# Moving the half-window shift of the value tiles (vB to vS) from the SP queue to the Activation queue

A Trainium2 kernel in raw Bass, reviewed for correctness before it was run.

## The reference

~~~python
import numpy as np
import jax
import jax.numpy as jnp
def _softmax(x, axis=-1):
    return jax.nn.softmax(x, axis=axis)
def _gelu(x):
    return jax.nn.gelu(x, approximate=True)
def _silu(x):
    return jax.nn.silu(x)
def _sigmoid(x):
    return jax.nn.sigmoid(x)
def _layernorm(x, axis=-1, eps=1e-05):
    m = jnp.mean(x, axis=axis, keepdims=True)
    v = jnp.var(x, axis=axis, keepdims=True)
    return (x - m) / jnp.sqrt(v + eps)
def _scatter_add(tgt, idx, src, axis=0):
    return tgt.at[idx].add(src)
def _segment_sum(src, seg, n):
    return jax.ops.segment_sum(src, seg, n)
kernel_name = 'mk_prb_d1_jaxref_r8_59ca1d'
def setup_inputs(seed: int=0):
    np.random.seed(seed)
    _w = jnp.asarray
    def _L0_attn_setup():
        import jax, jax.numpy as jnp
        import numpy as np
        B, T, D = (4, 128, 128)
        H, KVH = (16, 4)
        HD = D // H
        DFF = 512
        WINDOW = 32
        EPS = 1e-05
        def _layernorm(x, g, b):
            mu = jnp.mean(x, axis=-1, keepdims=True)
            var = jnp.mean(jnp.square(x - mu), axis=-1, keepdims=True)
            return (x - mu) * jax.lax.rsqrt(var + EPS) * g + b
        def _rope(x):
            half = HD // 2
            theta = 1.0 / 10000.0 ** (jnp.arange(half, dtype=jnp.float32) / half)
            pos = jnp.arange(x.shape[2], dtype=jnp.float32)
            freqs = jnp.outer(pos, theta)
            cos_f, sin_f = (jnp.cos(freqs), jnp.sin(freqs))
            x1, x2 = (x[..., :half], x[..., half:])
            return jnp.concatenate([x1 * cos_f - x2 * sin_f, x2 * cos_f + x1 * sin_f], axis=-1)
        key = jax.random.key(seed)
        ks = jax.random.split(key, 16)
        s = 0.02
        d = {'x': jax.random.normal(ks[0], (B, T, D), dtype=jnp.float32), 'Wq': jax.random.normal(ks[1], (D, H * HD), dtype=jnp.float32) * s, 'bq': jnp.zeros((H * HD,), jnp.float32), 'Wk': jax.random.normal(ks[2], (D, KVH * HD), dtype=jnp.float32) * s, 'bk': jnp.zeros((KVH * HD,), jnp.float32), 'Wv': jax.random.normal(ks[3], (D, KVH * HD), dtype=jnp.float32) * s, 'bv': jnp.zeros((KVH * HD,), jnp.float32), 'Wo': jax.random.normal(ks[4], (D, D), dtype=jnp.float32) * s, 'bo': jnp.zeros((D,), jnp.float32), 'g1': jnp.ones((D,), jnp.float32), 'b1': jnp.zeros((D,), jnp.float32), 'Wf1': jax.random.normal(ks[5], (D, DFF), dtype=jnp.float32) * s, 'bf1': jnp.zeros((DFF,), jnp.float32), 'Wf2': jax.random.normal(ks[6], (DFF, D), dtype=jnp.float32) * s, 'bf2': jnp.zeros((D,), jnp.float32), 'g2': jnp.ones((D,), jnp.float32), 'b2': jnp.zeros((D,), jnp.float32)}
        return d
    _L0_attn_in = _L0_attn_setup()
    def _L0_ffn_setup():
        import jax, jax.numpy as jnp
        import numpy as np
        DIM = 128
        DEPTH = 2
        HEADS = 8
        DIM_HEAD = 64
        WINDOW = 64
        INNER = HEADS * DIM_HEAD
        HID = int(DIM * 4 * 2 / 3)
        B, N = (2, 1024)
        QK_SCALE = 8.0
        def shift_token(t):
            t1, t2 = jnp.split(t, 2, axis=-1)
            t2 = jnp.pad(t2, ((0, 0), (1, 0), (0, 0)))[:, :-1]
            return jnp.concatenate([t1, t2], axis=-1)
        def l2norm(t):
            return t / jnp.clip(jnp.linalg.norm(t, axis=-1, keepdims=True), 1e-12)
        def rotate_half(x):
            x1, x2 = jnp.split(x, 2, axis=-1)
            return jnp.concatenate([-x2, x1], axis=-1)
        def rotary_xpos(q, k):
            n = q.shape[-2]
            half_idx = jnp.arange(0, DIM_HEAD, 2, dtype=jnp.float32)
            inv_freq = 1.0 / 10000.0 ** (half_idx / DIM_HEAD)
            t = jnp.arange(n, dtype=jnp.float32)
            freqs = t[:, None] * inv_freq[None, :]
            freqs = jnp.concatenate([freqs, freqs], axis=-1)
            base = (half_idx + 0.4 * DIM_HEAD) / (1.4 * DIM_HEAD)
            power = (t - n // 2) / float(WINDOW // 2)
            scale = base[None, :] ** power[:, None]
            scale = jnp.concatenate([scale, scale], axis=-1)
            cos, sin = (jnp.cos(freqs), jnp.sin(freqs))
            q = q * cos * scale + rotate_half(q) * sin * scale
            k = k * cos / scale + rotate_half(k) * sin / scale
            return (q, k)
        def local_attention(q, k, v):
            b, h, n, d = q.shape
            w = n // WINDOW
            bq = q.reshape(b, h, w, WINDOW, d) * QK_SCALE
            bk = k.reshape(b, h, w, WINDOW, d)
            bv = v.reshape(b, h, w, WINDOW, d)
            def look_around(t):
                p = jnp.pad(t, ((0, 0), (0, 0), (1, 0), (0, 0), (0, 0)))
                return jnp.concatenate([p[:, :, :w], p[:, :, 1:]], axis=3)
            bk, bv = (look_around(bk), look_around(bv))
            bt = jnp.arange(n).reshape(w, WINDOW)
            btp = jnp.pad(bt, ((1, 0), (0, 0)), constant_values=-1)
            btk = jnp.concatenate([btp[:w], btp[1:]], axis=1)
            sim = jnp.einsum('bhwid,bhwjd->bhwij', bq, bk)
            i = bt[:, :, None]
            j = btk[:, None, :]
            mask = (i < j) | (i > j + WINDOW) | (j == -1)
            sim = jnp.where(mask, -jnp.finfo(sim.dtype).max, sim)
            attn = jax.nn.softmax(sim, axis=-1)
            out = jnp.einsum('bhwij,bhwjd->bhwid', attn, bv)
            return out.reshape(b, h, n, d)
        def _layer(x, wqkv, qs, ksc, wo, lg, lb, w1, b1, w2, b2):
            b, n, _ = x.shape
            h = shift_token(x)
            qkv = h @ wqkv
            q, k, v = jnp.split(qkv, 3, axis=-1)
            to_heads = lambda t: t.reshape(b, n, HEADS, DIM_HEAD).transpose(0, 2, 1, 3)
            q, k, v = (to_heads(q), to_heads(k), to_heads(v))
            q = l2norm(q) * qs
            k = l2norm(k) * ksc
            q, k = rotary_xpos(q, k)
            o = local_attention(q, k, v)
            o = o.transpose(0, 2, 1, 3).reshape(b, n, INNER)
            x = x + o @ wo
            h = shift_token(x)
            mu = h.mean(-1, keepdims=True)
            var = h.var(-1, keepdims=True)
            h = (h - mu) / jnp.sqrt(var + 1e-05) * lg + lb
            h = h @ w1 + b1
            a, g = jnp.split(h, 2, axis=-1)
            h = a * jax.nn.gelu(g, approximate=False)
            x = x + h @ w2 + b2
            return x
        key = jax.random.key(seed)
        ks = jax.random.split(key, 6)
        return {'x': jax.random.normal(ks[0], (B, N, DIM), jnp.float32), 'wqkv': jax.random.normal(ks[1], (DEPTH, DIM, 3 * INNER), jnp.float32) * 0.02, 'q_scale': jnp.ones((DEPTH, DIM_HEAD), jnp.float32), 'k_scale': jnp.ones((DEPTH, DIM_HEAD), jnp.float32), 'wo': jax.random.normal(ks[2], (DEPTH, INNER, DIM), jnp.float32) * 0.02, 'ln_g': jnp.ones((DEPTH, DIM), jnp.float32), 'ln_b': jnp.zeros((DEPTH, DIM), jnp.float32), 'w1': jax.random.normal(ks[3], (DEPTH, DIM, 2 * HID), jnp.float32) * 0.02, 'b1': jnp.zeros((DEPTH, 2 * HID), jnp.float32), 'w2': jax.random.normal(ks[4], (DEPTH, HID, DIM), jnp.float32) * 0.02, 'b2': jnp.zeros((DEPTH, DIM), jnp.float32)}
    _L0_ffn_in = _L0_ffn_setup()
    _d = {'L0_attn_x': _L0_attn_in['x'], 'L0_attn_Wq': _L0_attn_in['Wq'], 'L0_attn_bq': _L0_attn_in['bq'], 'L0_attn_Wk': _L0_attn_in['Wk'], 'L0_attn_bk': _L0_attn_in['bk'], 'L0_attn_Wv': _L0_attn_in['Wv'], 'L0_attn_bv': _L0_attn_in['bv'], 'L0_attn_Wo': _L0_attn_in['Wo'], 'L0_attn_bo': _L0_attn_in['bo'], 'L0_attn_g1': _L0_attn_in['g1'], 'L0_attn_b1': _L0_attn_in['b1'], 'L0_attn_Wf1': _L0_attn_in['Wf1'], 'L0_attn_bf1': _L0_attn_in['bf1'], 'L0_attn_Wf2': _L0_attn_in['Wf2'], 'L0_attn_bf2': _L0_attn_in['bf2'], 'L0_attn_g2': _L0_attn_in['g2'], 'L0_attn_b2': _L0_attn_in['b2'], 'L0_ffn_wqkv': _L0_ffn_in['wqkv'], 'L0_ffn_q_scale': _L0_ffn_in['q_scale'], 'L0_ffn_k_scale': _L0_ffn_in['k_scale'], 'L0_ffn_wo': _L0_ffn_in['wo'], 'L0_ffn_ln_g': _L0_ffn_in['ln_g'], 'L0_ffn_ln_b': _L0_ffn_in['ln_b'], 'L0_ffn_w1': _L0_ffn_in['w1'], 'L0_ffn_b1': _L0_ffn_in['b1'], 'L0_ffn_w2': _L0_ffn_in['w2'], 'L0_ffn_b2': _L0_ffn_in['b2']}
    _x0 = _d['L0_attn_x']
    _d['L0_attn_x'] = jax.random.normal(jax.random.fold_in(jax.random.key(seed), 1), (4, 1024, 128), dtype=_x0.dtype)
    del _x0
    return _d
def reference(L0_attn_x, L0_attn_Wq, L0_attn_bq, L0_attn_Wk, L0_attn_bk, L0_attn_Wv, L0_attn_bv, L0_attn_Wo, L0_attn_bo, L0_attn_g1, L0_attn_b1, L0_attn_Wf1, L0_attn_bf1, L0_attn_Wf2, L0_attn_bf2, L0_attn_g2, L0_attn_b2, L0_ffn_wqkv, L0_ffn_q_scale, L0_ffn_k_scale, L0_ffn_wo, L0_ffn_ln_g, L0_ffn_ln_b, L0_ffn_w1, L0_ffn_b1, L0_ffn_w2, L0_ffn_b2):
    def _L0_attn_ref(x, Wq, bq, Wk, bk, Wv, bv, Wo, bo, g1, b1, Wf1, bf1, Wf2, bf2, g2, b2):
        import jax, jax.numpy as jnp
        import numpy as np
        B, T, D = (4, 128, 128)
        H, KVH = (16, 4)
        HD = D // H
        DFF = 512
        WINDOW = 32
        EPS = 1e-05
        def _layernorm(x, g, b):
            mu = jnp.mean(x, axis=-1, keepdims=True)
            var = jnp.mean(jnp.square(x - mu), axis=-1, keepdims=True)
            return (x - mu) * jax.lax.rsqrt(var + EPS) * g + b
        def _rope(x):
            half = HD // 2
            theta = 1.0 / 10000.0 ** (jnp.arange(half, dtype=jnp.float32) / half)
            pos = jnp.arange(x.shape[2], dtype=jnp.float32)
            freqs = jnp.outer(pos, theta)
            cos_f, sin_f = (jnp.cos(freqs), jnp.sin(freqs))
            x1, x2 = (x[..., :half], x[..., half:])
            return jnp.concatenate([x1 * cos_f - x2 * sin_f, x2 * cos_f + x1 * sin_f], axis=-1)
        Bt, Tt, _ = x.shape
        h = _layernorm(x, g1, b1)
        q = (h @ Wq + bq).reshape(Bt, Tt, H, HD).transpose(0, 2, 1, 3)
        k = (h @ Wk + bk).reshape(Bt, Tt, KVH, HD).transpose(0, 2, 1, 3)
        v = (h @ Wv + bv).reshape(Bt, Tt, KVH, HD).transpose(0, 2, 1, 3)
        group = H // KVH
        k = jnp.repeat(k, group, axis=1)
        v = jnp.repeat(v, group, axis=1)
        q, k = (_rope(q), _rope(k))
        scores = jnp.einsum('bhqd,bhkd->bhqk', q, k) / jnp.sqrt(jnp.float32(HD))
        row = jnp.arange(Tt)[:, None]
        col = jnp.arange(Tt)[None, :]
        valid = (col <= row) & (row - col < WINDOW)
        scores = jnp.where(valid, scores, jnp.float32(-1000000000.0))
        attn = jax.nn.softmax(scores, axis=-1)
        out = jnp.einsum('bhqk,bhkd->bhqd', attn, v)
        out = out.transpose(0, 2, 1, 3).reshape(Bt, Tt, D)
        x = x + (out @ Wo + bo)
        h2 = _layernorm(x, g2, b2)
        ff = jax.nn.gelu(h2 @ Wf1 + bf1, approximate=False) @ Wf2 + bf2
        return x + ff
    def _L0_ffn_ref(x, wqkv, q_scale, k_scale, wo, ln_g, ln_b, w1, b1, w2, b2):
        import jax, jax.numpy as jnp
        import numpy as np
        DIM = 128
        DEPTH = 2
        HEADS = 8
        DIM_HEAD = 64
        WINDOW = 64
        INNER = HEADS * DIM_HEAD
        HID = int(DIM * 4 * 2 / 3)
        B, N = (2, 1024)
        QK_SCALE = 8.0
        def shift_token(t):
            t1, t2 = jnp.split(t, 2, axis=-1)
            t2 = jnp.pad(t2, ((0, 0), (1, 0), (0, 0)))[:, :-1]
            return jnp.concatenate([t1, t2], axis=-1)
        def l2norm(t):
            return t / jnp.clip(jnp.linalg.norm(t, axis=-1, keepdims=True), 1e-12)
        def rotate_half(x):
            x1, x2 = jnp.split(x, 2, axis=-1)
            return jnp.concatenate([-x2, x1], axis=-1)
        def rotary_xpos(q, k):
            n = q.shape[-2]
            half_idx = jnp.arange(0, DIM_HEAD, 2, dtype=jnp.float32)
            inv_freq = 1.0 / 10000.0 ** (half_idx / DIM_HEAD)
            t = jnp.arange(n, dtype=jnp.float32)
            freqs = t[:, None] * inv_freq[None, :]
            freqs = jnp.concatenate([freqs, freqs], axis=-1)
            base = (half_idx + 0.4 * DIM_HEAD) / (1.4 * DIM_HEAD)
            power = (t - n // 2) / float(WINDOW // 2)
            scale = base[None, :] ** power[:, None]
            scale = jnp.concatenate([scale, scale], axis=-1)
            cos, sin = (jnp.cos(freqs), jnp.sin(freqs))
            q = q * cos * scale + rotate_half(q) * sin * scale
            k = k * cos / scale + rotate_half(k) * sin / scale
            return (q, k)
        def local_attention(q, k, v):
            b, h, n, d = q.shape
            w = n // WINDOW
            bq = q.reshape(b, h, w, WINDOW, d) * QK_SCALE
            bk = k.reshape(b, h, w, WINDOW, d)
            bv = v.reshape(b, h, w, WINDOW, d)
            def look_around(t):
                p = jnp.pad(t, ((0, 0), (0, 0), (1, 0), (0, 0), (0, 0)))
                return jnp.concatenate([p[:, :, :w], p[:, :, 1:]], axis=3)
            bk, bv = (look_around(bk), look_around(bv))
            bt = jnp.arange(n).reshape(w, WINDOW)
            btp = jnp.pad(bt, ((1, 0), (0, 0)), constant_values=-1)
            btk = jnp.concatenate([btp[:w], btp[1:]], axis=1)
            sim = jnp.einsum('bhwid,bhwjd->bhwij', bq, bk)
            i = bt[:, :, None]
            j = btk[:, None, :]
            mask = (i < j) | (i > j + WINDOW) | (j == -1)
            sim = jnp.where(mask, -jnp.finfo(sim.dtype).max, sim)
            attn = jax.nn.softmax(sim, axis=-1)
            out = jnp.einsum('bhwij,bhwjd->bhwid', attn, bv)
            return out.reshape(b, h, n, d)
        def _layer(x, wqkv, qs, ksc, wo, lg, lb, w1, b1, w2, b2):
            b, n, _ = x.shape
            h = shift_token(x)
            qkv = h @ wqkv
            q, k, v = jnp.split(qkv, 3, axis=-1)
            to_heads = lambda t: t.reshape(b, n, HEADS, DIM_HEAD).transpose(0, 2, 1, 3)
            q, k, v = (to_heads(q), to_heads(k), to_heads(v))
            q = l2norm(q) * qs
            k = l2norm(k) * ksc
            q, k = rotary_xpos(q, k)
            o = local_attention(q, k, v)
            o = o.transpose(0, 2, 1, 3).reshape(b, n, INNER)
            x = x + o @ wo
            h = shift_token(x)
            mu = h.mean(-1, keepdims=True)
            var = h.var(-1, keepdims=True)
            h = (h - mu) / jnp.sqrt(var + 1e-05) * lg + lb
            h = h @ w1 + b1
            a, g = jnp.split(h, 2, axis=-1)
            h = a * jax.nn.gelu(g, approximate=False)
            x = x + h @ w2 + b2
            return x
        for l in range(DEPTH):
            x = _layer(x, wqkv[l], q_scale[l], k_scale[l], wo[l], ln_g[l], ln_b[l], w1[l], b1[l], w2[l], b2[l])
        return x
    x = L0_attn_x
    xn = _layernorm(x, axis=-1)
    x = x + _L0_attn_ref(xn, L0_attn_Wq, L0_attn_bq, L0_attn_Wk, L0_attn_bk, L0_attn_Wv, L0_attn_bv, L0_attn_Wo, L0_attn_bo, L0_attn_g1, L0_attn_b1, L0_attn_Wf1, L0_attn_bf1, L0_attn_Wf2, L0_attn_bf2, L0_attn_g2, L0_attn_b2) + _L0_ffn_ref(xn, L0_ffn_wqkv, L0_ffn_q_scale, L0_ffn_k_scale, L0_ffn_wo, L0_ffn_ln_g, L0_ffn_ln_b, L0_ffn_w1, L0_ffn_b1, L0_ffn_w2, L0_ffn_b2)
    return x
_drawn_inputs = setup_inputs
def setup_inputs(seed=0):
    import zlib
    import numpy as np
    out = dict(_drawn_inputs(seed))
    spreads = {'L0_attn_bq': (0.0, 0.8),
     'L0_attn_bk': (0.0, 2.0),
     'L0_attn_bv': (0.0, 0.797),
     'L0_attn_bo': (0.0, 2.0),
     'L0_attn_g1': (1.0, 0.6),
     'L0_attn_b1': (0.0, 0.8),
     'L0_attn_bf1': (0.0, 2.0),
     'L0_attn_bf2': (0.0, 2.0),
     'L0_attn_g2': (1.0, 0.6),
     'L0_attn_b2': (0.0, 2.0),
     'L0_ffn_q_scale': (1.0, 0.6),
     'L0_ffn_k_scale': (1.0, 0.6),
     'L0_ffn_ln_g': (1.0, 0.6),
     'L0_ffn_ln_b': (0.0, 0.8),
     'L0_ffn_b1': (0.0, 0.8),
     'L0_ffn_b2': (0.0, 0.753)}
    factors = {'L0_attn_Wq': 8.0,
     'L0_attn_Wk': 8.0,
     'L0_attn_Wv': 8.0,
     'L0_attn_Wo': 5.494,
     'L0_attn_Wf1': 8.623,
     'L0_attn_Wf2': 2.879,
     'L0_ffn_wqkv': 5.967,
     'L0_ffn_wo': 5.924,
     'L0_ffn_w1': 8.0,
     'L0_ffn_w2': 8.0}
    for name, (base, spread) in spreads.items():
        noise = np.random.default_rng([zlib.crc32(name.encode()), seed]).standard_normal(out[name].shape)
        drawn = base * np.exp(spread * noise) if base else spread * noise
        out[name] = jnp.asarray(drawn.astype(out[name].dtype))
    for name, factor in factors.items():
        out[name] = (out[name] * factor).astype(out[name].dtype)
    return out
~~~

## The kernel before

This version passed the check below.

Parts that the change does not touch are left out, as marked.

~~~python
from contextlib import ExitStack
import concourse.bass as bass
from concourse import mybir
F32 = mybir.dt.float32
F32R = mybir.dt.float32r
BF16 = mybir.dt.bfloat16
I32 = mybir.dt.int32
ALU = mybir.AluOpType
ACT = mybir.ActivationFunctionType
AX_X = mybir.AxisListType.X
P = 128
BATCH, T, D = 4, 1024, 128
TILES = T // P
CH = 512
CHUNKS = T // CH
TPC = CH // P
LAYERS = 2
A_KV, A_GRP, A_HD, A_WIN, A_FF = 4, 4, 8, 32, 4
B_H, B_HD, B_WIN = 8, 64, 64
B_QK = 2 * B_H * B_HD // P
HID = 341
HID_T = [(0, 128), (128, 128), (256, HID - 256)]
EPS = 1e-5
A_QUARTERS = 4
A_W = T // A_WIN // A_QUARTERS
A_PIECES = A_QUARTERS * A_KV
A_E = 2 * A_HD
WA_Q, WA_QR, WA_K, WA_KR, WA_V = 0, 128, 256, 384, 512
WA_N = 544
(V_G1, V_B1, V_G2, V_B2, V_BO, V_BF2, V_BVR, V_BQ, V_BQR, V_BK, V_BKR, V_BF1, V_BLK) = (
    0, 1, 2, 3, 4, 5, 6, 7, 8, 9, 10, 11, 15)
V_L = 19
(VL_G, VL_B, VL_B2, VL_QS, VL_B1) = (0, 1, 2, 3, 5)
VL_N = 11
V_N = V_L + LAYERS * VL_N
STAGES = [("in", 4), ("a_proj", 8), ("a_wo", 4), ("a_ln", 2)]
# ... lines 37 to 47 left out
RING = 4
# ... lines 49 to 63 left out
def program(nc, x, wa, wo, wf1, wf2, wvr, vec, wb, wob, w1, w2, tabs, ident, center, ones, sum_heads, cbf, out):
    ctx = ExitStack()
    with ctx:
        def sb(name, shape, dt=F32):
            return ctx.enter_context(nc.sbuf_tensor(name, shape, dt))
        def sem(name):
            return ctx.enter_context(nc.semaphore(name))
# ... lines 71 to 87 left out
        CB = cbf.shape[1]
# ... lines 89 to 103 left out
        with (nc.sbuf_tensor("qZ", [P, T // A_WIN, A_GRP, A_WIN], F32) as qZ, nc.sbuf_tensor("kD", [P, T], F32) as kD,
              nc.sbuf_tensor("O_sb", [P, 2, A_W, A_KV, A_HD], F32) as O_sb,
              nc.sbuf_tensor("OT", [P, TILES, P], F32) as OT, nc.sbuf_tensor("H_sb", [P, 2, CH], F32) as H_sb):
# ... lines 107 to 114 left out
        with nc.sbuf_tensor("a_prob", [P, 4, CH], F32) as a_prob, nc.sbuf_tensor("a_probT", [P, 4, CH], F32) as a_probT:
            pass
        with nc.sbuf_tensor("prob", [P, 2, 2, 4, P], F32) as prob, nc.sbuf_tensor("probT", [P, 2, 2, 4, P], F32) as probT:
# ... lines 118 to 136 left out
        bank = ctx.enter_context(nc.psum_tensor("bank", [P, 8, 512], F32))
# ... lines 138 to 159 left out
        win_laid = [sem("turned_probs_copied_vector"), sem("turned_probs_copied_scalar")]
        win_heads = sem("window_heads_ready")
        tok_norm = sem("tokens_normed")
        mm_full = sem("product_ready")
# ... lines 164 to 218 left out
        NB = len(biases)
# ... lines 220 to 258 left out
        with nc.Block() as block:
            @block.sync
            def _(sp):
                sp.dma_start(xn_tok[:, :, :], tokens(x, 0)).then_inc(first_x, 16)
                for dst, src in ((wa_s[:, :], wa), (vec_s[:, :], vec), (wo_s[:, :, :], wo), (wf1_s[:, :], wf1),
                                 (wvr_s, wvr), (w1_s[:, :, :], w1)):
                    sp.dma_start(dst, src).then_inc(s_load, 16)
                sp.dma_start(tab_s[:, 4:6, :], tabs[:, 4:6, :]).then_inc(tab_a_in, 16)
                sp.dma_start(wb_s[:, :, :], wb).then_inc(late_in, 16)
                sp.dma_start(tab_s[:, 0:4, :], tabs[:, 0:4, :]).then_inc(tab_b_in, 16)
            @block.scalar
            def _(act):
# ... lines 271 to 276 left out
            def _(pool):
                pool.memset(vS[0:64, 0, :], 0.0).then_inc(setup_p, 1)
                pool.memset(xT[:, 0:1], 0.0).then_inc(setup_p, 1)
                pool.memset(eps_s[:, :], EPS).then_inc(setup_p, 1)
# ... lines 281 to 311 left out
                    g = V_L + l * VL_N + VL_G
                    dve.tensor_scalar(w1_s[:, l, :], w1_s[:, l, :], vec_s[:, g:g + 1], None,
                                      ALU.mult).then_inc(setup_v, 1)
                dve.wait_ge(setup_mm, 2)
                dve.tensor_tensor(bias[:, V_BO:V_BO + 1], bank[:, 1, 0:1], vec_s[:, V_BO:V_BO + 1],
                                  ALU.add).then_inc(setup_v, 1)
        def pair(br, c, k):
            return c * 2 + k if br < 0 else 4 + br * 16 + c * 8 + k
        def taken(eng, i):
            eng.wait_ge(drained[i % RING], i // RING + 1)
        def use_wait(eng, i):
            if i >= RING:
                eng.wait_ge(drained[i % RING], i // RING)
        h_tok = oT[:, 0, :].rearrange("p (t d) -> p t d", d=D)
        def ln_n(name, c):
            return {"a_ln": 0, "ln0": 1, "ln1": 2}[name] * CHUNKS + c
        def values_use(br, t):
            return USE0[f"v{br}{t // TPC}"] + t % TPC
        RAW0 = {0: 2, 1: 2 + 16}
        def on(l, t):
            return l * TILES + t
        def apart_at(c, j):
            return qZ[:, c * CH // A_WIN:(c + 1) * CH // A_WIN, j, :]
        def query_norm(t):
            return inv_norm[:, t // TPC, t % TPC, :, 2:4]
        def wide(ap):
            return ap.unsqueeze(2).to_broadcast([P, 4, P])
        with nc.Fori(0, BATCH) as b:
            with nc.Block() as block:
                out_b = tokens(out, b)
                @block.sync
                def _(sp):
                    sp.wait_ge(tok_norm, TILES)
                    sp.wait_ge(mm_full, 4)
                    sp.dma_start(xn_tok[:, :, :], tokens(x, b + 1)).then_inc(next_in, 16)
                    for jb in range(LAYERS * CHUNKS * B_QK):
                        l, slot = jb // (CHUNKS * B_QK), jb % 4
                        sp.wait_ge(raw_rdy, RAW0[l] + jb % (CHUNKS * B_QK) + 1)
                        if jb >= 4:
                            sp.wait_ge(prod_rdy, jb - 3)
                        for r in range(2):
                            sp.dma_start(rot[r::2, slot, :], raw[1 - r::2, slot, :]).then_inc(rot_rdy[slot], 16)
                        if jb % B_QK == B_QK - 1:
                            c = jb // B_QK % CHUNKS
                            for t in range(c * TPC, (c + 1) * TPC):
                                taken(sp, values_use(l, t))
                            if l:
                                sp.wait_ge(win_heads, on(l, 0))
                            t0, t1 = c * TPC, (c + 1) * TPC
                            sp.dma_start(vS[64:128, t0:t1, :], vB[0:64, t0:t1, :]).then_inc(v_shifted, 16)
                            u1 = min(t1, TILES - 1)
                            sp.dma_start(vS[0:64, t0 + 1:u1 + 1, :], vB[64:128, t0:u1, :]).then_inc(v_shifted, 16)
                    sp.wait_ge(win_heads, LAYERS * TILES)
                    sp.dma_start(x_tok[:, :, :], tokens(x, b)).then_inc(x_in, 16)
                    for c in range(CHUNKS):
                        sp.wait_ge(out_rdy, c + 1)
                        sp.dma_start(out_b[:, c * TPC:(c + 1) * TPC, :],
                                     x_tok[:, c * TPC:(c + 1) * TPC, :]).then_inc(out_done, 16)
                    sp.wait_ge(out_done, 16 * CHUNKS)
                @block.gpsimd
                def _(pool):
                    pool.memset(vbd[:, :, :, :], 0.0).then_inc(a_zero, 1)
                    pool.wait_ge(a_zero, 1)
                    for half in range(2):
                        pool.memset(vbd[64 * half:64 * half + 64, :, :, A_E * half + A_HD:A_E * half + A_HD + 1],
                                    1.0).then_inc(a_ones, 1)
                        pool.wait_ge(a_ones, half + 1)
                    for br in (-1, 0, 1):
                        for c in range(CHUNKS):
                            for k in range(2 if br < 0 else B_QK):
                                j = pair(br, c, k)
                                if br < 0:
                                    taken(pool, USE0["a_proj"] + c * 4 + 2 * k)
                                    taken(pool, USE0["a_proj"] + c * 4 + 2 * k + 1)
                                    dst = sq[:, c, :] if k else kD[:, cc(c)]
                                else:
                                    continue
                                pool.tensor_tensor(dst, pc[:, j % 2, :], ps_[:, j % 2, :],
                                                   ALU.add).then_inc(sum_rdy, 1)
                        for t in range(TILES if br >= 0 else 0):
                            n = on(br, t)
                            pool.wait_ge(win_rec, n + 1)
                            p = prob[:, t % 2, 1, :, :]
                            pool.tensor_tensor(p, p, wide(recb[:, t % 2, 1, :]), ALU.mult).then_inc(win_norm[1], 1)
                @block.tensor
                def _(pe):
                    def product(i, parts, signal=True):
                        use_wait(pe, i)
                        m = parts[0][0].shape[1]
                        n = parts[0][1].shape[1]
                        for q, (lhs, rhs) in enumerate(parts):
                            mm = pe.matmul(bank[0:m, i % RING, 0:n], lhs, rhs, start=(q == 0),
                                           stop=(q == len(parts) - 1))
                        mm.then_inc(mm_full, 1)
                    def group_scores(n, pieces):
                        if n == 0:
                            pe.wait_ge(sum_rdy, pair(-1, CHUNKS - 1, 0) + 1)
                            for i in range(USE0["a_wo"] - RING, USE0["a_wo"]):
                                taken(pe, i)
                        else:
                            if n >= 4:
# ... lines 413 to 438 left out
                    def group_weigh(n):
                        pe.wait_ge(a_laid, n + 1)
                        quarter, g = n // A_KV, n % A_KV
                        if n == 0:
                            pe.wait_ge(a_vlaid, 2)
                            pe.wait_ge(a_ones, 2)
                        if g == 0 and quarter >= 2:
                            pe.wait_ge(a_kept, quarter - 1)
                        for m in range(4):
# ... lines 448 to 464 left out
                    def attention():
                        group_scores(0, 2)
                        for n in range(A_PIECES + 8):
                            if n % 2 == 0 and n + 2 < A_PIECES:
                                group_scores(n + 2, 2)
                            if 4 <= n < A_PIECES + 4:
                                group_weigh(n - 4)
                            if 2 <= n < A_PIECES + 2:
                                group_turn(n - 2)
                            if n >= 8 and n % 4 == 0:
                                group_tokens((n - 8) // 4)
                            if n >= 11 and n % 4 == 3:
                                group_back((n - 11) // 4)
                    def group_out():
# ... lines 479 to 489 left out
                    def window_scores(l, t):
                        if t >= 2:
                            pe.wait_ge(win_exp, 2 * on(l, t - 1))
                        elif t == 0:
                            for i in range(USE0[f"wo{l}"] - RING, USE0[f"wo{l}"]):
                                taken(pe, i)
                            for k in range(4):
                                pe.wait_ge(sum_rdy, pair(l, 0, k) + 1)
                            taken(pe, norm_use(l, 0, 3))
                            pe.wait_ge(sum_rdy, pair(l, 1, B_QK - 1) + 1)
                        if t == TPC:
                            pe.wait_ge(side_free, l * 4 + 4)
                        dst = s_bank[t % 2]
# ... lines 503 to 505 left out
                        for h in range(4):
                            for half in range(2):
                                q0 = t * P + 64 * half
                                w = min(q0, B_WIN) + 64
                                for g in range(2):
                                    r = slice(64 * g, 64 * g + 64)
# ... lines 512 to 515 left out
                    def window_turn(l, t):
                        for g in range(2):
                            pe.wait_ge(win_norm[g], on(l, t) + 1)
                            if on(l, t):
                                pe.wait_ge(win_laid[g], on(l, t))
                            if t == 0:
                                pe.wait_ge(side_free, l * 4 + 4)
# ... lines 523 to 526 left out
                    def window_weigh(l, t):
                        for g in range(2):
                            pe.wait_ge(win_laid[g], on(l, t) + 1)
                        taken(pe, values_use(l, t))
                        pe.wait_ge(v_shifted, 32 * (l * CHUNKS + t // TPC + 1))
                        if on(l, t):
                            pe.wait_ge(on_rdy, on(l, t))
                        for h in range(4):
                            for half in range(2):
                                for g in range(2):
                                    v = (vB if half else vS)[:, t, (2 * h + g) * B_HD:(2 * h + g + 1) * B_HD]
                                    mm = pe.matmul(head_bank[1][64 * g:64 * g + 64,
                                                                    h * P + 64 * half:h * P + 64 * half + 64],
                                                   v, probT[:, t % 2, g, h, 64 * half:64 * half + 64],
                                                   start=True, stop=True, skip_group_check=True)
                        mm.then_inc(win_heads, 1)
                    def window_attention(l):
                        for t in range(TILES):
# ... lines 545 to 550 left out
                            if t == 6:
                                pe.wait_ge(on_rdy, on(l, TPC))
                                for f in range(4):
                                    mm = pe.matmul(early, wob_s[:, l, f, :], oT[:, f, cc(0)], start=(f == 0),
# ... lines 555 to 584 left out
                    for c in range(CHUNKS):
                        for w in range(2):
                            i = USE0["in"] + 2 * c + w
                            use_wait(pe, i)
                            if w:
                                pe.wait_ge(tok_norm, (c + 1) * TPC)
                            for tt in range(TPC):
                                t = c * TPC + tt
# ... lines 593 to 610 left out
                    layernorm("a_ln", lambda c: aT[:, cc(c)],
                              lambda c: [taken(pe, USE0["a_wo"] + w) for w in range(4)])
                    pe.wait_ge(late_in, 16 * 4)
                    for l in range(LAYERS):
                        def sum_squares(c, part):
                            for m in range(4):
                                k = 4 * part + m
                                taken(pe, qk_use(l, c, k))
                                mm = pe.matmul(bank[32 * m:32 * m + 32, 4 + c, :], sum_s[:, part, :], sq[:, m, :],
                                               start=(part == 0), stop=(part == 1), skip_group_check=True)
                            mm.then_inc(ss_done, 1)
                        def turn_sums(c):
                            pe.wait_ge(sums_copied, l * CHUNKS + c + 1)
                            for tt in range(TPC):
                                mm = pe.transpose(bank[:, 4 + c, tt * P:(tt + 1) * P],
                                                  ss[:, c, tt * P:(tt + 1) * P], ident_s[:, :])
                            mm.then_inc(sums_turned, 1)
                        def turn_norms(c):
                            pe.wait_ge(rsp_rdy, l * CHUNKS + c + 1)
                            for tt in range(TPC):
                                mm = pe.transpose(bank[0:24, 6 + c, tt * 64:(tt + 1) * 64].bitcast(BF16),
                                                  rsp[:, c, tt, :], identb)
# ... lines 633 to 644 left out
                        for c in range(CHUNKS):
                            pe.wait_ge(shift_rdy, l * 4 + c + 1)
                            for k in range(B_QK):
                                u, at = qk_use(l, c, k), qk_tile(k) * P
                                if l == 0 or c or k >= 3:
                                    product(u, [(wb_s[:, l, at:at + P], hT[:, cc(c)])])
                                if k == 5:
                                    sum_squares(c, 0)
                                if c and k == 3:
                                    turn_norms(0)
                                if c and k >= 4:
                                    spread_norms(0, (k - 4,))
                            if l == 0 and c == 0:
                                ln_mean("a_ln")
                            for tt in range(TPC):
                                t = c * TPC + tt
                                product(USE0[f"v{l}{c}"] + tt, [(hT[:, t * P:(t + 1) * P], wb_s[:, l, 1024:1536])])
                                if tt == 0:
# ... lines 663 to 669 left out
                        window_attention(l)
                        pe.wait_ge(on_rdy, on(l, TILES))
                        product(USE0[f"wo{l}"], [(wob_s[:, l, f, :], oT[:, f, cc(1)]) for f in range(4)])
                        a_hidden(l, 0)
                        pe.wait_ge(shift_rdy, l * 4 + 4)
                        product(USE0[f"ln{l}"], [(center_s[:, :], hT[:, cc(1)])])
                        a_hidden(l, 1)
                        taken(pe, USE0[f"ln{l}"])
                        product(USE0[f"ln{l}_mean"], [(ones_s[:, 0:P], sq[:, 1, :])])
                        a_output(l)
# ... lines 680 to 686 left out
                        def mlp_output(c):
                            for f in range(3):
                                taken(pe, ffn_use(l, c, 2 * f))
                            product(ffn_use(l, c, 6), [(w2_s[0:w, l, f, :], oT[0:w, f, cc(c)])
                                                       for f, (_, w) in enumerate(HID_T)])
# ... lines 692 to 701 left out
                    for c in range(CHUNKS):
                        i = USE0["out"] + c
                        pe.wait_ge(fin_rdy, c + 1)
                        use_wait(pe, i)
                        for tt in range(TPC):
                            t = c * TPC + tt
                            mm = pe.transpose(bank[:, i % RING, tt * P:(tt + 1) * P], aT[:, t * P:(t + 1) * P],
                                              ident_s[:, :])
                        mm.then_inc(mm_full, 1)
                @block.scalar
                def _(act):
                    def attention():
# ... lines 714 to 730 left out
                        for n in range(A_PIECES + 9):
                            if n < A_PIECES:
                                probs(n)
                            if n >= 8 and n % 4 == 0 and n < A_PIECES + 8:
                                rows((n - 8) // 4)
                            if n >= 12 and n % 4 == 0:
                                keep((n - 12) // 4)
                            if 2 <= n < A_PIECES + 2:
# ... lines 739 to 742 left out
                    def window_probs(l, t):
                        act.wait_ge(win_max, on(l, t) + 1)
                        if on(l, t) >= 2:
                            act.wait_ge(win_turned, 2 * (on(l, t) - 1))
                        for h in range(4):
                            ins = act.activation(prob[:, t % 2, 0, h, :], s_bank[t % 2][:, 0, h * P:(h + 1) * P],
# ... lines 749 to 757 left out
                    def window_lay(l, t):
                        act.wait_ge(win_turned, 2 * on(l, t) + 2)
                        if on(l, t) >= 2:
                            act.wait_ge(win_heads, on(l, t) - 1)
                        act.activation(probT[:, t % 2, 1, :, :], turn_bank[1].rearrange("p (h q) -> p h q", h=4),
                                       ACT.Copy).then_inc(win_laid[1], 1)
                    def window_out(l, t):
                        act.wait_ge(win_heads, on(l, t) + 1)
                        act.activation(oT[:, :, t * P:(t + 1) * P],
                                       head_bank[1].rearrange("p (f q) -> p f q", f=4), ACT.Copy).then_inc(on_rdy, 1)
                    def window_attention(l):
                        copy_norms(l, 1)
                        for t in range(TILES):
                            window_probs(l, t)
                            if t >= 2:
                                window_out(l, t - 2)
                            if t >= 1:
                                window_lay(l, t - 1)
                        window_out(l, TILES - 2)
                        window_lay(l, TILES - 1)
                        act.wait_ge(early_cen, l + 1)
                        act.activation(sq[:, 2, :], early, ACT.Copy)
                        act.activation(sq[:, 0, :], early, ACT.Square).then_inc(early_copied, 1)
                        window_out(l, TILES - 1)
                    def ln_buffers(name, c):
                        if name == "a_ln":
                            return [oT[:, r, cc(c)] for r in range(4)]
                        return [buf[:, c, :] for buf in (raw, sq, pc, ps_)]
                    def layernorm(name):
                        for c in range(CHUNKS):
                            i = USE0[name] + c
                            centred, square, _, _ = ln_buffers(name, c)
                            act.wait_ge(mm_full, i + 1)
                            act.activation(centred, bank[:, i % RING, :], ACT.Copy).then_inc(raw_rdy, 1)
                            act.activation(square, bank[:, i % RING, :], ACT.Square).then_inc(drained[i % RING], 1)
                    def ln_root(name):
                        u = USE0[f"{name}_mean"]
                        for c in range(CHUNKS):
                            act.wait_ge(mm_full, u + c + 1)
                            act.activation(ln_buffers(name, c)[2], bank[:, (u + c) % RING, :], ACT.Ln,
                                           bias=eps_s[:, 0:1]).then_inc(drained[(u + c) % RING], 1)
                        for c in range(CHUNKS):
                            taken(act, u + c)
                            _, _, log, root = ln_buffers(name, c)
                            act.activation(root, log, ACT.Exp, scale=-0.5).then_inc(rstd_rdy, 1)
                    def a_hidden(c, half):
                        for q in range(2):
                            i, f = USE0[f"a_hid{c}{half}"] + q, 2 * half + q
                            act.wait_ge(mm_full, i + 1)
                            act.activation(oT[:, f, cc(c)], bank[:, i % RING, :], ACT.Gelu,
                                           bias=bias[:, V_BF1 + f:V_BF1 + f + 1]).then_inc(drained[i % RING], 1)
                    for c in range(CHUNKS):
                        for w in range(2):
                            i = USE0["in"] + 2 * c + w
                            act.wait_ge(mm_full, i + 1)
                            act.activation(xc(c) if w == 0 else hT[:, cc(c)], bank[:, i % RING, :], ACT.Copy)\
                               .then_inc(drained[i % RING], 1)
                    def apart(c):
                        act.wait_ge(sum_rdy, pair(-1, c, 1) + 1)
                        for j in range(2):
                            ins = act.activation(apart_at(c, j), sq[:, c, :].rearrange("p (w q) -> p w q", q=A_WIN), ACT.Identity,
                                                 scale=vec_s[:, V_BLK + j:V_BLK + j + 1])
                        ins.then_inc(q_apart[0], 1)
                    apart(0)
                    act.wait_ge(a_val, 1)
                    act.wait_ge(a_zero, 1)
                    for half in range(2):
                        r = slice(64 * half, 64 * half + 64)
                        act.activation(vbd[r, :, :, A_E * half:A_E * half + A_HD],
                                       head_bank[0][r, :].rearrange("p (w g d) -> p w g d", g=A_KV, d=A_HD),
                                       ACT.Copy).then_inc(a_vlaid, 1)
                    apart(1)
                    attention()
                    layernorm("a_ln")
                    for l in range(LAYERS):
                        for c in range(CHUNKS):
                            for k in range(B_QK):
                                i, j = qk_use(l, c, k), pair(l, c, k)
                                jb = j - 4
                                act.wait_ge(mm_full, i + 1)
                                if jb >= 4:
                                    act.wait_ge(prod_rdy, jb - 3)
                                g = V_L + l * VL_N + VL_QS + qk_tile(k) // 4
                                act.activation(raw[:, jb % 4, :], bank[:, i % RING, :], ACT.Identity,
                                               scale=vec_s[:, g:g + 1]).then_inc(raw_rdy, 1)
                                if jb >= 4:
                                    act.wait_ge(ss_done, jb // 4)
                                act.activation(sq[:, jb % 4, :], bank[:, i % RING, :], ACT.Square)\
                                   .then_inc(drained[i % RING], 1)
                                if c and k == 3:
                                    copy_norms(l, 0)
                            if l == 0 and c == 0:
                                ln_root("a_ln")
                            for tt in range(TPC):
                                i, t = USE0[f"v{l}{c}"] + tt, c * TPC + tt
                                if tt == 0:
                                    act.wait_ge(ss_done, (l * CHUNKS + c + 1) * 2)
                                    act.activation(ss[:, c, :], bank[:, 4 + c, :], ACT.Copy)\
                                       .then_inc(sums_copied, 1)
                                act.wait_ge(mm_full, i + 1)
                                if l:
                                    act.wait_ge(win_heads, on(l, 0))
                                act.activation(vB[:, t, :], bank[:, i % RING, :], ACT.Copy)\
                                   .then_inc(drained[i % RING], 1)
                        window_attention(l)
                        a_hidden(l, 0)
                        i = USE0[f"ln{l}"]
                        act.wait_ge(mm_full, i + 1)
                        act.activation(sq[:, 3, :], bank[:, i % RING, :], ACT.Copy)
                        act.activation(sq[:, 1, :], bank[:, i % RING, :], ACT.Square).then_inc(drained[i % RING], 1)
                        a_hidden(l, 1)
                        i = USE0[f"ln{l}_mean"]
                        act.wait_ge(early_mean, l + 1)
                        act.activation(pc[:, 0, :], early, ACT.Ln, bias=eps_s[:, 0:1]).then_inc(early_log, 1)
                        act.wait_ge(mm_full, i + 1)
                        act.activation(pc[:, 1, :], bank[:, i % RING, :], ACT.Ln,
                                       bias=eps_s[:, 0:1]).then_inc(drained[i % RING], 1)
                        act.wait_ge(early_log, l + 1)
                        act.activation(ps_[:, 0, :], pc[:, 0, :], ACT.Exp, scale=-0.5).then_inc(rstd_rdy, 1)
                        taken(act, i)
                        act.activation(ps_[:, 1, :], pc[:, 1, :], ACT.Exp, scale=-0.5).then_inc(rstd_rdy, 1)
                        for c in range(CHUNKS):
                            for f, (s, w) in enumerate(HID_T):
                                i = ffn_use(l, c, 2 * f + 1)
                                n = (l * CHUNKS + c) * 3 + f
                                act.wait_ge(mm_full, i + 1)
                                before = c * 3 + f - 2
                                if before >= 0:
                                    taken(act, ffn_use(l, before // 3, 2 * (before % 3)))
                                bc = V_L + l * VL_N + VL_B1 + 3 + f
                                act.activation(gel[0:w, n % 2, :], bank[0:w, i % RING, :], ACT.Gelu,
                                               bias=bias[0:w, bc:bc + 1]).then_inc(drained[i % RING], 1)
                @block.vector
                def _(dve):
                    link = linker(dve, v_link)
                    def rotated(l, c, k):
                        if k < 0:
                            c, k = c - 1, k + B_QK
                        j = pair(l, c, k)
                        if j == 4:
                            dve.wait_ge(mm_full, USE0["a_wo"] + 4)
                        elif c == 0 and k == 0:
                            dve.wait_ge(win_scored, on(l, 0))
                        dve.wait_ge(prod_rdy, j - 4 + 1)
                        dve.tensor_tensor(qk[:, qk_tile(k), cc(c)], pc[:, j % 2, :], ps_[:, j % 2, :],
                                          ALU.add).then_inc(sum_rdy, 1)
                    def rotate(br, c, k, i, ct, st):
                        j = pair(br, c, k)
                        A = br < 0
# ... lines 907 to 917 left out
                        else:
                            jb = j - 4
                            dve.wait_ge(raw_rdy, RAW0[br] + c * 8 + k + 1)
                            dve.tensor_tensor(pc[:, j % 2, :], raw[:, jb % 4, :], ct, ALU.mult)
                            if c or k:
                                rotated(br, c, k - 1)
                            dve.wait_ge(rot_rdy[jb % 4], 32 * (jb // 4 + 1))
                            dve.tensor_tensor(ps_[:, j % 2, :], rot[:, jb % 4, :], st, ALU.mult).then_inc(prod_rdy, 1)
                    def attention():
                        def maximum(n, pieces):
# ... lines 928 to 946 left out
                        for n in range(A_PIECES):
                            maximum(n, 2)
                            if n == 1:
                                apart(1)
                            if n >= 11 and n % 4 == 3:
                                even((n - 11) // 4)
                        for quarter in range(2, A_QUARTERS):
                            even(quarter)
                    def window_maxima(l, t):
                        dve.wait_ge(win_scored, on(l, t) + 1)
                        if on(l, t) >= 2:
                            dve.wait_ge(win_exp, 2 * (on(l, t) - 1))
                        b_ = negb[:, t % 2, :, :]
                        link(dve.tensor_reduce(b_, s_bank[t % 2].rearrange("p g (h k) -> p g h k", h=4),
                                               AX_X, ALU.max, negate=True))
                        dve.tensor_tensor(b_, b_, query_norm(t).rearrange("p h g -> p g h"), ALU.mult).then_inc(win_max, 1)
                    def window_lay(l, t):
                        dve.wait_ge(win_turned, 2 * on(l, t) + 1)
                        if on(l, t) >= 2:
                            dve.wait_ge(win_heads, on(l, t) - 1)
                        dve.tensor_copy(probT[:, t % 2, 0, :, :], turn_bank[0].rearrange("p (h q) -> p h q", h=4))\
                           .then_inc(win_laid[0], 1)
                    def window_scale(l, t):
                        n = on(l, t)
                        dve.wait_ge(win_exp, 2 * n + 1)
                        link(dve.reciprocal(recb[:, t % 2, 0, :], sumb[:, t % 2, 0, :]))
# ... lines 973 to 1033 left out
                    for l in range(LAYERS):
                        vl = V_L + l * VL_N
                        def norms(c):
# ... lines 1037 to 1040 left out
                            y = inv_norm[:, c, :, :, 0:2]
                            r_ = nw[:, 2, 0:32].rearrange("p (t k e) -> p t k e", t=TPC, k=4)
                            part = [rsp[:, c, :, 8 * m:8 * (m + 1)].rearrange("p t (k e) -> p t k e", k=4) for m in range(3)]
                            link(dve.tensor_copy(part[0], y))
# ... lines 1045 to 1055 left out
                        for c in range(CHUNKS):
                            for k in range(B_QK):
                                if c and k == 0:
                                    norms(0)
                                if c and k >= 4:
                                    scale(0, (k - 4,))
                                r = 2 if k < 4 else 0
# ... lines 1063 to 1128 left out
def host_constants():
# ... lines 1130 to 1167 left out
    parts += [np.tile(band, (1, A_W)), np.concatenate([edge, np.tile(band, (1, A_W - 1))], axis=1)]
    window = allow(r[:, None] % 64 + B_WIN - r[None, :], B_WIN, False)
    first = np.where((r[:, None] < 64) & (r[None, :] < B_WIN), f(-1e30), window)
    parts += [np.tile(window, (1, 4)), np.tile(first, (1, 4))]
# ... lines 1172 to 1231 left out
def kernel(**inputs):
# ... lines 1233 to 1237 left out
    args = {k: nc.dram_tensor(k, v.shape, mybir.dt.from_np(v.dtype), kind="ExternalInput").ap()
            for k, v in arrays.items()}
    out = nc.dram_tensor("out", (BATCH, T, D), F32, kind="ExternalOutput").ap()
# ... lines 1241 to 1243 left out
~~~

## The change

The windowed attention needs a copy of the values displaced by 64 tokens, which DMAs build in `vS` from `vB`. The change takes those DMAs off the SP queue, where they sat between the rotary row-swap DMAs, and lets the Activation engine, which writes `vB`, issue them through a new helper `shift_values`. Chunk 0 is shifted just after the first query/key tile of chunk 1, and chunk 1 just before window attention. The rotary DMAs then no longer queue behind the value waits and the large value copies.

~~~diff
--- before.py
+++ after.py
@@ -350,18 +350,8 @@
                         if jb >= 4:
                             sp.wait_ge(prod_rdy, jb - 3)
                         for r in range(2):
                             sp.dma_start(rot[r::2, slot, :], raw[1 - r::2, slot, :]).then_inc(rot_rdy[slot], 16)
-                        if jb % B_QK == B_QK - 1:
-                            c = jb // B_QK % CHUNKS
-                            for t in range(c * TPC, (c + 1) * TPC):
-                                taken(sp, values_use(l, t))
-                            if l:
-                                sp.wait_ge(win_heads, on(l, 0))
-                            t0, t1 = c * TPC, (c + 1) * TPC
-                            sp.dma_start(vS[64:128, t0:t1, :], vB[0:64, t0:t1, :]).then_inc(v_shifted, 16)
-                            u1 = min(t1, TILES - 1)
-                            sp.dma_start(vS[0:64, t0 + 1:u1 + 1, :], vB[64:128, t0:u1, :]).then_inc(v_shifted, 16)
                     sp.wait_ge(win_heads, LAYERS * TILES)
                     sp.dma_start(x_tok[:, :, :], tokens(x, b)).then_inc(x_in, 16)
                     for c in range(CHUNKS):
                         sp.wait_ge(out_rdy, c + 1)
@@ -799,8 +789,15 @@
                         for c in range(CHUNKS):
                             taken(act, u + c)
                             _, _, log, root = ln_buffers(name, c)
                             act.activation(root, log, ACT.Exp, scale=-0.5).then_inc(rstd_rdy, 1)
+                    def shift_values(l, c):
+                        t0, t1 = c * TPC, (c + 1) * TPC
+                        for t in range(t0, t1):
+                            taken(act, values_use(l, t))
+                        act.dma_start(vS[64:128, t0:t1, :], vB[0:64, t0:t1, :]).then_inc(v_shifted, 16)
+                        u1 = min(t1, TILES - 1)
+                        act.dma_start(vS[0:64, t0 + 1:u1 + 1, :], vB[64:128, t0:u1, :]).then_inc(v_shifted, 16)
                     def a_hidden(c, half):
                         for q in range(2):
                             i, f = USE0[f"a_hid{c}{half}"] + q, 2 * half + q
                             act.wait_ge(mm_full, i + 1)
@@ -843,8 +840,10 @@
                                 if jb >= 4:
                                     act.wait_ge(ss_done, jb // 4)
                                 act.activation(sq[:, jb % 4, :], bank[:, i % RING, :], ACT.Square)\
                                    .then_inc(drained[i % RING], 1)
+                                if c and k == 0:
+                                    shift_values(l, 0)
                                 if c and k == 3:
                                     copy_norms(l, 0)
                             if l == 0 and c == 0:
                                 ln_root("a_ln")
@@ -858,8 +857,9 @@
                                 if l:
                                     act.wait_ge(win_heads, on(l, 0))
                                 act.activation(vB[:, t, :], bank[:, i % RING, :], ACT.Copy)\
                                    .then_inc(drained[i % RING], 1)
+                        shift_values(l, 1)
                         window_attention(l)
                         a_hidden(l, 0)
                         i = USE0[f"ln{l}"]
                         act.wait_ge(mm_full, i + 1)
~~~

## The check

The check is the build for the chip, then a run in the instruction-level simulator with its race detector on. The run must end, and the outputs must be finite and agree with the reference within bounds. The ways it can end:

A. it passes
B. a data race: two accesses to the same memory (SBUF, PSUM or DRAM) that nothing orders, a PSUM bank conflict among them
C. a semaphore race: a wait that different increments can meet, or an increment or clear that is not ordered with a wait and can change what the wait sees
D. deadlock or hang: instructions wait on each other for ever, whether the build finds the cycle, the simulator stops, or the run times out
E. NaN or inf turns up in an output or on the way
F. wrong values: finite, but they differ from the reference by more than the check allows
G. a read of memory that was never written or still holds another tile's data, or an access out of bounds
H. the build refuses the kernel: no space, an operand or instruction that the hardware rules do not allow, or a check of the builder such as low-precision accumulation
I. the chip stops the program with an error

## The review, before the run

**Source of the copy (`vB`, read after write).** Activation writes `vB[:, t, :]` and increments `drained[i % RING]`. `shift_values` runs `taken(act, values_use(l, t))` for all four tiles before either DMA. Activation must not rely on program order here, because a DMA is triggered without waiting for earlier engine work to finish. These waits close that gap. They name increments that Activation has already issued, so they cannot block for ever.

**Destination (`vS`, write after read).** The old SP code had `if l: sp.wait_ge(win_heads, on(l, 0))`; the helper has no such line. Activation's value loop has `act.wait_ge(win_heads, on(l, 0))` before each layer-1 write of `vB`, and the helper then waits for those writes. `on(1, 0)` is 8, and `win_heads` reaches 8 only after all eight layer-0 `window_weigh` calls. The order is therefore kept transitively. Between batches the block's end separates readers from writers.

**`vB` overwritten while a DMA reads it.** Layer 1 writes `vB` after `win_heads >= 8`. PE reached that after `v_shifted >= 64`, so both layer-0 pairs had landed. Within a layer, chunk 0's DMAs read tiles 0–3 while Activation writes tiles 4–7.

**Regions.**
- Chunk 0 writes `vS[64:128, 0:4]` and `vS[0:64, 1:5]`.
- Chunk 1 writes `vS[64:128, 4:8]` and `vS[0:64, 5:8]`.
- These are disjoint and the same as before. `vS[0:64, 0]` keeps its setup zero.

**Counts on `v_shifted`.** There are two DMAs of 16 per chunk, two chunks and two layers, giving 128 per batch. PE waits for 32, 64, 96 and 128 through `32 * (l * CHUNKS + t // TPC + 1)`. The last wait covers every DMA, so none is in flight at the end of the block.

**Knowledge lost or gained by the new issuer.** This matters if `vS` shares memory with an earlier buffer.
- SP issued chunk 0 of layer 0 after `prod_rdy >= 4`. Activation issues it after `jb = 8`, which waited for `prod_rdy >= 5` and `ss_done >= 2`.
- For chunk 1, both sides know `prod_rdy >= 12`.
- In layer 1 the pairs are 20 against 21, then 28 against 28. Activation never knows less.

**SP without its waits.** The next rotary DMA waits for `raw_rdy` from an activation that follows the value copies, so the order of those DMAs does not weaken. The `x_tok` load still waits for `win_heads >= 16`, which implies `v_shifted >= 128`. Any sharing of memory between `x_tok` and the value buffers stays safe.

**Deadlock.** PE needs `v_shifted` only in `window_weigh`. Activation issues chunk 1's shift before `window_attention(l)`, and nothing it awaits on the way depends on that layer's counts of `v_shifted`. No cycle appears.

**Build.** Activation is a hardware-DGE issuer. The operands are the same same-dtype copies that SP issued, and the helper is defined before its calls.

**Least trust: the shared count of `v_shifted`.** Both chunks' DMAs can now be outstanding on one semaphore, and nothing Activation waits for proves that chunk 0 landed before chunk 1 is issued. Before, rotary DMAs sat between the pairs on the same queue, and their completion was observed through `prod_rdy`. The Trainium skill's page "DMA: Bandwidth & Descriptors" warns that engine-level increments of two DMAs in flight can together meet an intermediate wait.

A checker that splits each DMA over its engines could object to PE's wait for 32. A checker that orders DMAs of one queue sees chunk 0's 32 arrive first. One that orders none of them would already have had reason to reject the earlier version, which also had no wait on `v_shifted` between the pairs. That version passed, so the suspicion is small but not fully closed on hardware grounds.

**Numerics.** The same bytes move, so values do not change.

Chances: A 86%, B 4%, C 6%, D 1%, E 0.5%, F 1%, G 0.5%, H 0.5%, I 0.5%.

Forecast: A

## The result

The version failed with a semaphore race.

~~~text
SemaphoreRace: PE (I-1176) waits for semaphore $111 values_shifted >= 32, which can be met by Activation (I-2400) (incremented it to 16), Activation (I-2401) (incremented it to 32) and also by Activation (I-2453) (incremented it to 48), Activation (I-2454) (incremented it to 64): on hardware the wait may pass after either.
~~~

## The repair

A later version passed the same check. Against the failing version:

~~~diff
--- before.py
+++ after.py
@@ -512,19 +512,19 @@
                                 pe.wait_ge(side_free, l * 4 + 4)
                             for h in range(4):
                                 mm = pe.transpose(turn_bank[g][:, h * P:(h + 1) * P], prob[:, t % 2, g, h, :],
                                                   ident_s[:, :])
                             mm.then_inc(win_turned, 1)
                     def window_weigh(l, t):
                         for g in range(2):
                             pe.wait_ge(win_laid[g], on(l, t) + 1)
                         taken(pe, values_use(l, t))
-                        pe.wait_ge(v_shifted, 32 * (l * CHUNKS + t // TPC + 1))
+                        pe.wait_ge(v_shifted, 32 * CHUNKS * (l + 1))
                         if on(l, t):
                             pe.wait_ge(on_rdy, on(l, t))
                         for h in range(4):
                             for half in range(2):
                                 for g in range(2):
                                     v = (vB if half else vS)[:, t, (2 * h + g) * B_HD:(2 * h + g + 1) * B_HD]
                                     mm = pe.matmul(head_bank[1][64 * g:64 * g + 64,
                                                                     h * P + 64 * half:h * P + 64 * half + 64],
                                                    v, probT[:, t % 2, g, h, 64 * half:64 * half + 64],
~~~

## Why

**The increments.** In layer 0 the helper `shift_values` runs twice, and each run starts two DMAs that end in `.then_inc(v_shifted, 16)`. Chunk 0 takes the semaphore to 16 and 32, and chunk 1 takes it to 48 and 64. These are the four values in the message, so I-2400 and I-2401 are chunk 0's pair, and I-2453 and I-2454 are chunk 1's.

**The wait.** The failing line is `pe.wait_ge(v_shifted, 32 * (l * CHUNKS + t // TPC + 1))`. With `l` = 0 and `t` from 0 to 3 it asks for 32. It is meant to prove that chunk 0's pair has landed.

**Why 32 no longer means chunk 0.** Activation calls `shift_values(l, 1)` before `window_attention(l)`. The first `window_weigh` waits for `win_laid[g]`, and Activation raises `win_laid[1]` only inside `window_attention`. So all four DMAs have been issued before PE can get past that wait to the one for 32.

Between the two calls the printed code of Activation waits for `mm_full`, `prod_rdy`, `ss_done` and others, but not for `v_shifted` (the body of `copy_norms` is left out). Nothing shows that chunk 0's increments are complete when chunk 1's DMAs start. Increments of either pair can therefore make up the 32, and the checker says so: "on hardware the wait may pass after either".

**Why the version before could pass with the same wait.** There SP issued chunk 0's pair after the rotary DMAs of `jb` = 7. The rotary DMAs of `jb` = 8 to 11 came behind it on the same queue.

The Vector engine waited for them with `dve.wait_ge(rot_rdy[jb % 4], 32 * (jb // 4 + 1))`, before the product that raises `prod_rdy`. SP issued chunk 1's pair only after `sp.wait_ge(prod_rdy, jb - 3)` at `jb` = 15, which is 12 and so covers `jb` = 11.

Completed later DMAs of the same queue thus stood between the two pairs. The change put the value copies on Activation's queue and left the rotary DMAs on SP's. Activation still learns `prod_rdy >= 12`, but that count no longer says anything about the value copies.

That this is the rule by which the checker accepted the old version is an inference. It fits both results, but no message states it.

**The repair.** The wait becomes `32 * CHUNKS * (l + 1)`, which is 64 in layer 0 and 128 in layer 1. No increment of layer 1 can count towards the 64, because Activation writes `vB` for layer 1 only after `act.wait_ge(win_heads, on(l, 0))`, with `on(1, 0)` = 8. PE reaches 8 only after its layer-0 waits.

So each threshold is the full sum of all `v_shifted` DMAs issued so far in the batch, and it can be met only when every one has landed. This is a cure. It adds no cycle, since chunk 1's shift is already issued before PE gets there. The cost that the code shows is that tiles 0 to 3 also wait for chunk 1. The repair is this one line, and the DMAs stay on Activation.

**Not settled.** In layer 1 the wait for 96 has the same form against 128, but the message names only the 32. Waiting on Activation for chunk 0's total before issuing chunk 1, or giving each chunk its own semaphore, should also remove the ambiguity (not run). How `v_shifted` is handled between batches is in lines left out.

## On a chip

It could do harm: by the Trainium skill's page "DMA: Bandwidth & Descriptors", each of up to 16 engines posts its own +1, so fifteen engines with chunk 0 done give 30, two of chunk 1's increments make 32, and PE reads `vS` partitions that the sixteenth engine has not yet written. That page reports stale partitions on trn2 from two DMAs in flight on one semaphore. For this kernel it is not run, and the long stretch of work between the two pairs should make it unlikely in any one trip.

## The review in hindsight

The review named the cause under "Least trust", down to the skill page's warning, and still gave C only 6% and forecast A.

The step that went wrong is "One that orders none of them would already have had reason to reject the earlier version". Besides a checker that splits each DMA over its engines, which it named as one that could object, it allowed only two kinds: one that orders all DMAs of a queue, and one that orders none. The missing kind was in its own preceding sentences: "rotary DMAs sat between the pairs on the same queue, and their completion was observed through `prod_rdy`". Under that reading the old version is ordered and the new one is not, so the old pass was no evidence for the new code.

"Activation never knows less" holds for the counts it compares, and it was about memory that `vS` might share. It did not ask what `prod_rdy` (12 and 12) proves about the pair of copies before. Following `prod_rdy` back to `rot_rdy`, and then to the queue that carries the rotary DMAs, would have shown that the count covers SP's queue only.

The checks of regions, reuse of `vB` and `vS`, totals and deadlock agree with the result.

## What to carry to other kernels

When DMAs move to another issuing engine, list what later DMAs on the old queue were taken to prove about them, because a semaphore count that keeps its value can lose that meaning. Being on the same queue does not by itself prove that an earlier DMA has landed. If two groups of DMAs share one semaphore, a wait for the first group's total is sound only if that group is known to have landed before the second is issued. Otherwise look at waiting for the total of everything that can have been issued by then, or at a semaphore for each group, and check the counts again over every loop trip. A pass of the earlier version does not carry over until the ordering it rested on has been found again in the new code.
